# A change to a kernel

A Trainium2 kernel in raw Bass. Each change is traced through the code before it is run; then its result is given, and at the end why.

## The inputs

From the reference program:

~~~python
kernel_name = 'mk_adaln_attn_ffn_d1_seqx_r8_8ddb86'
~~~

The reference program's inputs, by name, type and shape:

~~~text
x: float32 [4, 256, 256]
fside_BxSxS_0: float32 [4, 256, 256]
cond_512: float32 [4, 64]
L0_cond_w: float32 [256]
L0_cond_u: float32 [256]
L0_attn_W_in: float32 [256, 256]
L0_attn_b_in: float32 [256]
L0_attn_W_gate: float32 [256, 256]
L0_attn_b_gate: float32 [256]
L0_attn_forget_lambda: float32 [256]
L0_cond2_w: float32 [256]
L0_cond2_u: float32 [256]
L0_ffn_w_router: float32 [8, 256]
L0_ffn_wg: float32 [8, 640, 256]
L0_ffn_wu: float32 [8, 640, 256]
L0_ffn_wd: float32 [8, 256, 640]
L0_ffn_sg: float32 [2, 640, 256]
L0_ffn_su: float32 [2, 640, 256]
L0_ffn_sd: float32 [2, 256, 640]
~~~

## The kernel

This version passes the check below. Parts that the changes do not touch are left out, as marked.

~~~python
from contextlib import ExitStack
import numpy as np
import concourse.bass as bass
from concourse import mybir
ALU = mybir.AluOpType
ACT = mybir.ActivationFunctionType
F32 = mybir.dt.float32
I32 = mybir.dt.int32
U32 = mybir.dt.uint32
AX_X = mybir.AxisListType.X
P = 128
B, T, C = 4, 256, 256
TD = 64
E, NSH, I = 8, 2, 640
CC = C // P
NTOK = B * T
TT = NTOK // P
TB = T // P
IC = I // P
GU = 2 * I
WCOLS = CC * GU + IC * C
DOWN = CC * GU
NTILES = 2 * TT + E - 1
NPAD = NTILES + 1
SEG = T + 1
W1 = CC * SEG + 1
BEFORE_PROJECT = 6
BEFORE_BETA = 8
NPAR = 7 * CC
RES = 4
ROW = C + 4
LIM = 30.0
EXP_LIM = float(np.exp(np.float32(LIM)))
def build(nc, ctx, xT, fT_d, cond, params, winT, wgateT, wrT, wall, slots, out):
    def sem(name):
        return ctx.enter_context(nc.semaphore(name))
    s_const_in = sem("const_in")
    s_f0_in = sem("f0_in")
    s_frest_in = sem("frest_in")
    s_x0_in = sem("x0_in")
    s_xrest_in = sem("xrest_in")
    s_attnw_in = sem("attnw_in")
    s_shared_in = sem("shared_in")
# ... lines 44 to 58 left out
    s_par3 = sem("par3")
    s_cond_s = sem("cond_s")
    s_cond_t = sem("cond_t")
    s_decay_f = sem("decay_f")
    s_sc_ok = sem("sc_ok")
    s_df = sem("df")
# ... lines 65 to 78 left out
    s_eu1 = sem("eu1")
    s_euv0 = sem("euv0")
    s_euv1 = sem("euv1")
    s_d0 = sem("d0")
    s_d1 = sem("d1")
    s_sc0 = sem("sc0")
    s_sc1 = sem("sc1")
    s_fb0 = sem("fb0")
    s_fb1 = sem("fb1")
    s_sum0 = sem("sum0")
    s_sum1 = sem("sum1")
    s_den0 = sem("den0")
    s_den1 = sem("den1")
    s_th0 = sem("th0")
    s_th1 = sem("th1")
    s_z0 = sem("z0")
    s_z1 = sem("z1")
    s_gate_r = sem("gate_r")
    s_gate_i = sem("gate_i")
    s_thr = sem("thr")
    s_thi = sem("thi")
    s_al = sem("al")
    s_sq = sem("sq")
    s_om = sem("om")
    s_beta = sem("beta")
    s_xb0 = sem("xb0")
    s_xb = sem("xb")
    s_h = sem("h")
    s_x1 = sem("x1")
    s_x2t = sem("x2t")
    s_lgt = sem("lgt")
# ... lines 110 to 159 left out
    def sb(name, shape, dt=F32):
        return ctx.enter_context(nc.sbuf_tensor("sb_" + name, shape, dt))
    WE = sb("weights", [P, E + NSH, WCOLS])
    Z1 = sb("z_first", [P, CC, T])
    X1T = sb("x1_t", [P, CC, T])
    X2T = sb("x2_t", [P, CC, T])
    XR = sb("x2_rows", [P, TT, ROW])
    IDENT2 = sb("ident_twice", [P, P])
    BASE = sb("base_rows", [P, TB, C])
    ACTS = sb("shared_act", [P, NSH, IC, T])
    TG = sb("tanh_gate", [P, 2, T])
    TGG = sb("gate_times_tanh", [P, 2, T])
    WIN = sb("w_in", [P, 2, CC, C])
    WR = sb("w_router", [P, CC, E])
    IDENT = sb("ident", [P, P])
    TRI = sb("tri", [P, P])
    ONES = sb("ones", [P, T])
    ZROW = sb("zero_row", [P, ROW])
    COND = sb("cond", [P, B, TD])
    PAR = sb("params", [P, 96])
    XS = sb("slot_rows", [P, 2, ROW])
    XST = sb("slot_x_t", [P, 2, CC, P])
    WT = sb("slot_weight", [P, NPAD])
    WM = sb("slot_weight_tmp", [P, NPAD])
    TK = sb("slot_token", [P, NPAD])
    TI = sb("slot_token_idx", [P, 2], U32)
    LG = sb("neg_logits", [P, TT, E])
    SC = sb("scores", [P, TT, E])
    MX = sb("top8", [P, TT, E])
    IX = sb("top8_idx", [P, TT, E], U32)
    IXF = sb("top2_idx", [P, 2, TT])
    OH = sb("onehot", [P, 2, TT, E])
    SEL = sb("chosen", [P, TT, E])
    TOT = sb("tile_totals", [P, E, TT])
    INC = sb("running_totals", [P, E, TT])
    POS = sb("positions", [P, E, TT])
    CMP = sb("compare", [P, NPAD, E])
    NT = sb("tiles_of_expert", [P, E])
    CT = sb("tiles_up_to", [P, E])
    ST = sb("first_slot", [P, E])
    SLF = sb("slot_f", [P, 2 * TT])
    SLI = sb("slot_idx", [P, 2 * TT], U32)
    EJF = sb("tile_expert", [P, NPAD])
    EJI = sb("tile_expert_i", [P, NPAD], I32)
    WS = sb("weight_sum", [P, TT])
    IOE = sb("iota_e", [P, TT, E])
    IO128 = sb("iota_128", [P, E, E])
    IOJ = sb("iota_tiles", [P, NPAD, E])
    MASK = sb("scan_mask", [P, E, TT])
    col = {}
    at = 0
    for name, n in (("w", 4), ("u", 4), ("bias", 4), ("lam", 2), ("hb", 4), ("ew", 4), ("dec0", 4),
                    ("sc", 2), ("lt", 2), ("ls", 2), ("ls2", 2), ("lp", 2), ("la", 2), ("lq", 2), ("lm", 2),
                    ("ct", 4), ("ctt", 4), ("df", 4), ("os", 4), ("op", 4), ("dec", 16), ("eps", 1), ("one", 1)):
        col[name] = (at, n)
        at += n
    assert at <= 96
    def par(name, i=0, n=None):
        a, k = col[name]
        return PAR[:, a + i:a + i + (k if n is None else n)]
    late = WE[:, RES:E, :].rearrange("p e n -> p (e n)")
    used = [0]
    def carve(region, at, n):
        a = at[0]
        at[0] += n
        return region[:, a:a + n]
    EK = carve(late, used, 2 * W1).rearrange("p (k w) -> p k w", k=2)
    EU = [carve(late, used, 2 * CC * T).rearrange("p (k n) -> p k n", k=2) for _ in range(2)]
    D = [carve(late, used, W1) for _ in range(2)]
    SF = carve(late, used, 2 * W1).rearrange("p (k w) -> p k w", k=2)
    SBK = carve(late, used, 2 * W1).rearrange("p (k w) -> p k w", k=2)
    TH = carve(late, used, CC * T)
    THR = carve(late, used, CC * T)
    THI = carve(late, used, CC * T)
    AL = carve(late, used, W1)
    XB = carve(late, used, W1)
    H = carve(late, used, W1)
    BT = THR
    assert used[0] <= (E - 1 - RES) * WCOLS
    XA = carve(late, used, CC * NTOK).rearrange("p (c n) -> p c n", c=CC)
    FA = carve(late, used, CC * NTOK).rearrange("p (c n) -> p c n", c=CC)
    assert used[0] <= (E - RES) * WCOLS
    used2 = [0]
    dead = WE[:, E, :]
    SG = carve(dead, used2, I)
    GA = carve(dead, used2, I)
    GAT = carve(dead, used2, I)
    YB = carve(dead, used2, 2 * C).rearrange("p (b n) -> p b n", b=2)
    def data(w1):
        return w1[:, 1:W1].rearrange("p (c t) -> p c t", c=CC)[:, :, 0:T]
    def two(a):
        return a.rearrange("p (c t) -> p c t", c=CC)
    PS = ctx.enter_context(nc.psum_tensor("ps", [P, 8, 512], F32))
    flat = PS[:, :, :].rearrange("p b n -> p (b n)")
# ... lines 254 to 257 left out
    LOGC = TB * E
    CUMC, TOTC = 64, 64 + TT * E
    block = ctx.enter_context(nc.Block())
    @block.sync
    def _(sp):
        rows = "(c p) n -> p c n"
        fv, xv = fT_d.rearrange(rows, p=P), xT.rearrange(rows, p=P)
        sp.dma_start(FA[:, :, 0:T], fv[:, :, 0:T]).then_inc(s_f0_in, 16)
        sp.dma_start(XA[:, :, 0:T], xv[:, :, 0:T]).then_inc(s_x0_in, 16)
        sp.dma_start(WIN[:, 0, :, :], winT.rearrange(rows, p=P)).then_inc(s_attnw_in, 16)
        sp.dma_start(WIN[:, 1, :, :], wgateT.rearrange(rows, p=P)).then_inc(s_attnw_in, 16)
        sp.dma_start(WR[:, :, :], wrT.rearrange(rows, p=P)).then_inc(s_attnw_in, 16)
        sp.dma_start(FA[:, :, T:], fv[:, :, T:]).then_inc(s_frest_in, 16)
        sp.dma_start(XA[:, :, T:], xv[:, :, T:]).then_inc(s_xrest_in, 16)
        for j in range(NSH):
            sp.dma_start(WE[:, E + j, :], wall[E + j]).then_inc(s_shared_in, 16)
        sp.wait_ge(s_zrow, 2)
        slot_v = slots.rearrange("(j p) c -> p j c", p=P)
        sp.dma_start(slot_v, ZROW[:, :].unsqueeze(1).to_broadcast([P, NPAD, ROW])).then_inc(s_slots_init, 16)
        sp.dma_start(out[NTOK:NTOK + P, :], ZROW[:, 0:C]).then_inc(s_out_stored, 16)
        for e in range(RES):
            sp.dma_start(WE[:, e, :], wall[e]).then_inc(s_early_in, 16)
        out_v = out[0:NTOK, :].rearrange("(b t p) c -> p b t c", b=B, p=P)
        with sp.Fori(1, B - 1) as n:
            sp.wait_ge(s_base, n)
            sp.dma_start(out_v[:, bass.ds(n - 1, 1), :, :], BASE[:, :, :].unsqueeze(1)).then_inc(s_out_stored, 16)
        sp.wait_ge(s_x1, B)
        sp.dma_start(WE[:, E - 1, :], wall[E - 1]).then_inc(s_late_in, 16)
        sp.wait_ge(s_z1, B)
        for e in range(RES, E - 1):
            sp.dma_start(WE[:, e, :], wall[e]).then_inc(s_late_in, 16)
        sp.wait_ge(s_base, B - 1)
        sp.dma_start(out_v[:, B - 2, :, :], BASE[:, :, :]).then_inc(s_out_stored, 16)
        sp.wait_ge(s_rows_done, 16 * 2 * TT)
        tiles = slots.rearrange("(j p) c -> p j c", p=P)
        xs = (s_xs_a, s_xs_b)
        for t in range(2):
            sp.dma_start(XS[:, t, :], tiles[:, t, :]).then_inc(xs[t], 16)
        sp.wait_ge(s_base, B)
        sp.dma_start(out_v[:, B - 1, :, :], BASE[:, :, :]).then_inc(s_out_stored, 16)
        with sp.Fori(1, NPAD // 2) as h:
            for p in range(2):
                t = sp.snap(2 * h + p)
                sp.wait_ge(s_xt_done, t - 1)
                sp.wait_ge(s_w_done, t - 1)
                sp.dma_start(XS[:, p:p + 1, :], tiles[:, bass.ds(t, 1), :]).then_inc(xs[p], 16)
    @block.gpsimd
    def _(pool):
# ... lines 306 to 309 left out
        g.memset(IDENT2[:, :], 0.0).then_inc(s_consts, 1)
        pool.wait_ge(s_consts, 4)
        g.affine_select(out=IDENT[:, :], in_=IDENT[:, :], compare_op=ALU.not_equal, fill=1.0, base=0,
                        pattern=[[-1, P]], channel_multiplier=1).then_inc(s_ident_ok, 1)
        g.affine_select(out=IDENT2[:, :], in_=IDENT2[:, :], compare_op=ALU.not_equal, fill=2.0, base=0,
                        pattern=[[-1, P]], channel_multiplier=1).then_inc(s_ident_ok, 1)
        g.affine_select(out=TRI[:, :], in_=TRI[:, :], compare_op=ALU.is_ge, fill=0.0, base=0,
                        pattern=[[1, P]], channel_multiplier=-1).then_inc(s_tri0, 1)
        exact = dict(allow_small_or_imprecise_dtypes=True)
        g.iota(ZROW[:, ROW - 1:ROW], [[0, 1]], base=NTOK, channel_multiplier=1, **exact).then_inc(s_zrow, 2)
        g.iota(XR[:, :, ROW - 1], [[P, TT]], base=0, channel_multiplier=1, **exact).then_inc(s_tokc, 1)
# ... lines 321 to 323 left out
        g.memset(MASK[:, :, :], 1.0).then_inc(s_seps, 1)
        pool.wait_ge(s_seps, 1)
        g.memset(MASK[:, :, 0:1], 0.0).then_inc(s_tri1, 1)
        pool.wait_ge(s_par3, 2)
        g.tensor_tensor(par("ls"), par("ls"), par("lt"), ALU.mult).then_inc(s_par3, 1)
        pool.wait_ge(s_par3, 3)
        g.tensor_tensor(par("ls2"), par("ls"), par("ls"), ALU.mult).then_inc(s_par3, 1)
        pool.wait_ge(s_par3, 4)
        g.tensor_scalar(par("lp"), par("ls2"), 1.0 / 17, 1.0 / 15, ALU.mult, ALU.add).then_inc(s_par3, 1)
        step = 5
        for k in (13, 11, 9, 7, 5, 3, 1):
            pool.wait_ge(s_par3, step)
            g.tensor_tensor(par("lp"), par("lp"), par("ls2"), ALU.mult).then_inc(s_par3, 1)
            pool.wait_ge(s_par3, step + 1)
            g.tensor_scalar(par("lp"), par("lp"), 1.0 / k, None, ALU.add).then_inc(s_par3, 1)
            step += 2
        pool.wait_ge(s_par3, step)
        g.tensor_tensor(par("lp"), par("lp"), par("ls"), ALU.mult).then_inc(s_par3, 1)
        pool.wait_ge(s_par3, step + 1)
        g.tensor_scalar(par("lp"), par("lp"), -8.0, None, ALU.mult).then_inc(s_par3, 1)
        g.tensor_scalar(par("lm"), par("lam"), 0.0, -4.0, ALU.max, ALU.mult).then_inc(s_par3, 1)
        pool.wait_ge(s_par3, step + 3)
        g.tensor_tensor(par("sc"), par("lp"), par("lm"), ALU.add).then_inc(s_sc_ok, 1)
        pool.wait_ge(s_sl_done, 1)
        pool.wait_ge(s_xrc, 1)
        pool.wait_ge(s_xr, B)
        pool.wait_ge(s_slots_init, 16)
        for k in range(2):
            for tt in range(TT):
                j = k * TT + tt
                g.indirect_dma_start(slots, bass.IndirectOffsetOnAxis(SLI[:, j:j + 1], axis=0),
                                     XR[:, tt, :], None).then_inc(s_rows_done, 16)
        def accumulate(t, p, first=False):
            pool.wait_ge(s_y_done, t + 1)
            if not first:
                pool.wait_ge(s_acc, 16 * t)
            pool.sem_inc(s_turn, 1)
            pool.wait_ge(s_out_stored, 16 * (B + 1))
            g.indirect_dma_start(out, bass.IndirectOffsetOnAxis(TI[:, p:p + 1], axis=0), YB[:, p, :],
                                 None, compute_op=ALU.add).then_inc(s_acc, 16)
        accumulate(0, 0, first=True)
        with pool.Fori(0, NTILES // 2) as h:
            for k in range(2):
                accumulate(2 * h + (1 + k), (1 + k) % 2)
        pool.wait_ge(s_acc, 16 * NTILES)
    def tokens(tile, n):
        return tile[:, :, n * T:(n + 1) * T] if isinstance(n, int) else tile[:, :, bass.ds(n * T, T)]
    def first(n):
        return isinstance(n, int) and n == 0
    def column(name, n, i=0):
        a, _ = col[name]
        return PAR[:, a + i + n:a + i + n + 1] if isinstance(n, int) else PAR[:, bass.ds(n + (a + i), 1)]
    @block.scalar
    def _(act):
        a = nc.scalar
        act.dma_start(PAR[:, 0:NPAR], params).then_inc(s_const_in, 16)
        act.dma_start(COND[:, :, :], cond.partition_broadcast(P)).then_inc(s_const_in, 16)
        def keys(n, n1):
            act.wait_ge(s_kmin, n1)
            a.activation(data(EK[:, 0, :]), data(EK[:, 1, :]), ACT.Exp).then_inc(s_ek, 1)
        def decays(n, n1, L):
            for cc in range(CC):
                last = a.activation(D[L][:, 1 + cc * SEG:1 + cc * SEG + T], ONES[:, :], ACT.Copy,
                                    scale=column("dec", n, (L * CC + cc) * B))
            last.then_inc((s_d0, s_d1)[L], 1)
        def exp_uk(n, n1, L):
            for cc in range(CC):
                last = a.activation(EU[L][:, 0, cc * T:(cc + 1) * T], tokens(FA, n)[:, cc, :], ACT.Exp,
                                    bias=par("u", L * CC + cc, 1))
            last.then_inc((s_eu0, s_eu1)[L], 1)
        def next_keys(n, n1):
            n2 = n + 2 if isinstance(n, int) else act.snap(n + 2)
            keys(n1, n2)
            decays(n1, n2, 0)
            exp_uk(n1, n2, 0)
        def tanh_x(n, n1):
            if first(n):
                act.wait_ge(s_x0_in, 16)
            else:
                act.wait_ge(s_xrest_in, 16)
            a.activation(two(TH), tokens(XA, n), ACT.Tanh, scale=0.5).then_inc(s_th0, 1)
        def invert(n, n1, L):
            act.wait_ge((s_den0, s_den1)[L], n1)
            if L == 1:
                act.wait_ge(s_xb0, n1)
            a.activation(Z1[:, :, :], two(EU[L][:, 0, :]), ACT.Ln).then_inc((s_ln0, s_ln1)[L], 1)
            act.wait_ge((s_ln0, s_ln1)[L], n)
            a.activation(Z1[:, :, :], Z1[:, :, :], ACT.Exp, scale=-1.0).then_inc((s_rc0, s_rc1)[L], 1)
        def gates(n, n1):
            act.wait_ge(s_gate_r, n1)
# ... lines 414 to 423 left out
            for cc in range(CC):
                last = a.activation(THI[:, cc * T:(cc + 1) * T], psI[:, cc * T:(cc + 1) * T], ACT.Tanh,
                                    scale=0.5, bias=par("hb", cc, 1))
            last.then_inc(s_thi, 1)
            act.wait_ge(s_al, n1)
            a.activation(two(BT), data(AL), ACT.Square).then_inc(s_sq, 1)
            act.wait_ge(s_sq, n1)
            a.activation(BT, BT, ACT.Identity, scale=-1.0, bias=par("one")).then_inc(s_om, 1)
        def beta(n, n1):
            act.wait_ge(s_om, n1)
            a.activation(BT, BT, ACT.Sqrt, bias=par("eps")).then_inc(s_beta, 1)
        def tanh_x1(n, n1):
            act.wait_ge(s_x1, n1)
            a.activation(two(TH), X1T[:, :, :], ACT.Tanh, scale=0.5).then_inc(s_th1, 1)
        def rows(n, n1):
            act.wait_ge(s_x2t, n1)
            dst = XR[:, 2 * n:2 * n + 2, 0:C] if isinstance(n, int) else XR[:, bass.ds(2 * n, 2), 0:C]
            a.copy(dst, psR.rearrange("p (t c) -> p t c", t=TB)).then_inc(s_xr, 1)
        def base_rows(m, m1):
            act.wait_ge(s_down_done, m1)
            act.wait_ge(s_out_stored, 16 * m1)
            a.activation(BASE[:, :, :].rearrange("p t c -> p (t c)"), psB, ACT.Copy,
                         scale=0.5).then_inc(s_base, 1)
        def tanh_gate(m, c):
            act.wait_ge(s_gu_done, m * (NSH * IC) + (c + 1))
            if c >= 2:
                act.wait_ge(s_act_done, m * (NSH * IC) + (c - 1))
            a.activation(TG[:, c % 2, :], PS[:, c % 4, 0:T], ACT.Tanh, scale=0.5).then_inc(s_tg_done, 1)
        act.wait_ge(s_const_in, 32)
        a.activation(par("ew"), par("w"), ACT.Exp).then_inc(s_par0, 1)
        act.wait_ge(s_par0, 1)
        a.activation(par("dec0"), par("ew"), ACT.Exp, scale=-1.0).then_inc(s_par1, 1)
        keys(0, 1)
        act.wait_ge(s_cond_s, 1)
        a.activation(par("ctt"), par("ct"), ACT.Tanh, scale=0.5).then_inc(s_cond_t, 1)
        act.wait_ge(s_thr_lam, 1)
        a.activation(par("lt"), par("la"), ACT.Exp, scale=-1.0).then_inc(s_par2, 1)
        act.wait_ge(s_decay_f, 1)
        act.wait_ge(s_ones_ok, 1)
        decays(0, 1, 0)
        exp_uk(0, 1, 0)
        decays(0, 1, 1)
        exp_uk(0, 1, 1)
        tanh_x(0, 1)
        act.wait_ge(s_sc_ok, 1)
        gates(0, 1)
        beta(0, 1)
        tanh_x1(0, 1)
        next_keys(0, 1)
        def batch(n, n1, m, last):
            rows(m, n)
# ... lines 475 to 489 left out
            if last:
                act.wait_ge(s_lg, B)
                a.activation(SC[:, :, :], LG[:, :, :], ACT.Exp).then_inc(s_r_e, 1)
            else:
                next_keys(n, n1)
            base_rows(m, n)
        with act.Fori(1, B - 1) as n:
            n1 = act.snap(n + 1)
            batch(n, n1, act.snap(n - 1), False)
        batch(B - 1, B, B - 2, True)
        rows(B - 1, B)
        for c in range(NSH * IC):
            tanh_gate(B - 1, c)
        def slot_x(t, p):
            act.wait_ge(s_xt_done, t + 1)
            act.wait_ge(s_at_done, t - 1)
            act.wait_ge(s_up_done, t - 1)
            a.copy(XST[:, p, :, :].rearrange("p c n -> p (c n)"), psX).then_inc(s_xst_done, 1)
        def silu(t, p, first):
            act.wait_ge(s_gate_done, t + 1)
            if not first:
                act.wait_ge(s_ga_done, t)
            a.activation(SG, psGU[p][:, 0:I], ACT.Silu).then_inc(s_sg_done, 1)
        def act_t(t):
            act.wait_ge(s_at_done, t + 1)
            a.copy(GAT, psA).then_inc(s_att_done, 1)
# ... lines 516 to 518 left out
        base_rows(B - 1, B)
        silu(0, 0, True)
        with act.Fori(0, NTILES // 2) as h:
            for k in range(2):
# ... lines 523 to 525 left out
                slot_x(t + 1, 1 - p)
                silu(t, p, False)
        act_t(NTILES - 1)
    @block.vector
    def _(dve):
        v = nc.vector
        for row in (EK[:, 0, :], EK[:, 1, :], D[0], D[1], AL, XB):
            v.memset(row[:, 0:W1:SEG], 0.0)
        v.memset(par("eps"), 1e-6)
        v.memset(par("one"), 1.0)
        v.memset(ONES[:, :], 1.0).then_inc(s_ones_ok, 1)
        def key_min(n, n1):
            dve.wait_ge(s_f0_in if first(n) else s_frest_in, 16)
            v.tensor_scalar(data(EK[:, 1, :]), tokens(FA, n), LIM, None, ALU.min).then_inc(s_kmin, 1)
        key_min(0, 1)
        dve.wait_ge(s_const_in, 32)
        v.scalar_tensor_tensor(par("la"), par("lam"), -1.0, par("lam"), ALU.mult, ALU.max).then_inc(s_thr_lam, 1)
        v.tensor_reduce(par("ct"), COND[:, :, :], AX_X, ALU.add).then_inc(s_cond_s, 1)
        v.tensor_scalar(par("hb"), par("bias"), 0.5, None, ALU.mult)
        dve.wait_ge(s_cond_t, 1)
        v.tensor_scalar(par("df"), par("ctt"), 0.25, 0.75, ALU.mult, ALU.add).then_inc(s_df, 1)
        v.tensor_scalar(par("os"), par("ctt"), -0.05, -0.45, ALU.mult, ALU.add)
        v.tensor_scalar(par("op"), par("ctt"), 0.05, 0.45, ALU.mult, ALU.add)
        dve.wait_ge(s_df, 1)
        dve.wait_ge(s_par1, 1)
        for lc in range(2 * CC):
            last = v.tensor_scalar(par("dec", lc * B, B), par("df"), par("dec0", lc, 1), None, ALU.mult)
        last.then_inc(s_decay_f, 1)
        dve.wait_ge(s_par2, 1)
        v.tensor_scalar(par("lq"), par("lt"), 2.0, None, ALU.add).then_inc(s_par3, 1)
        dve.wait_ge(s_par3, 1)
        v.reciprocal(par("ls"), par("lq")).then_inc(s_par3, 1)
        def keys(n, n1):
            dve.wait_ge(s_ek, n1)
            v.tensor_tensor(data(EK[:, 1, :]), data(EK[:, 0, :]), tokens(FA, n), ALU.mult).then_inc(s_ekv, 1)
        def euk_v(n, n1, L):
            dve.wait_ge((s_eu0, s_eu1)[L], n1)
            v.scalar_tensor_tensor(two(EU[L][:, 1, :]), two(EU[L][:, 0, :]), EXP_LIM, tokens(FA, n), ALU.min,
                                   ALU.mult).then_inc((s_euv0, s_euv1)[L], 1)
        def scans(n, n1, L, back):
            if not back:
                dve.wait_ge((s_d0, s_d1)[L], n1)
                dve.wait_ge(s_ekv, n1)
            for k in range(2):
                if back:
                    last = v.tensor_tensor_scan(SBK[:, k, ::-1], D[L][:, ::-1], EK[:, k, ::-1], 0.0,
                                                ALU.mult, ALU.add)
                else:
                    last = v.tensor_tensor_scan(SF[:, k, :], D[L], EK[:, k, :], 0.0, ALU.mult, ALU.add)
            if back:
                last.then_inc((s_sc0, s_sc1)[L], 1)
        def sums(n, n1, L):
            dve.wait_ge((s_sc0, s_sc1)[L], n1)
            for cc in range(CC):
                a0 = 1 + cc * SEG
                last = v.scalar_tensor_tensor(SF[:, :, a0:a0 + T], SBK[:, :, a0 + 1:a0 + 1 + T], D[L][:, a0:a0 + 1],
                                              SF[:, :, a0:a0 + T], ALU.mult, ALU.add)
            last.then_inc((s_fb0, s_fb1)[L], 1)
            dve.wait_ge((s_fb0, s_fb1)[L], n1)
            dve.wait_ge((s_euv0, s_euv1)[L], n1)
            v.scalar_tensor_tensor(two(EU[L][:, 0, :]), two(EU[L][:, 0, :]), EXP_LIM, data(SF[:, 0, :]), ALU.min,
                                   ALU.add).then_inc((s_sum0, s_sum1)[L], 1)
            v.tensor_tensor(two(EU[L][:, 1, :]), data(SF[:, 1, :]), two(EU[L][:, 1, :]),
                            ALU.add).then_inc((s_sum0, s_sum1)[L], 1)
            dve.wait_ge((s_sum0, s_sum1)[L], 2 * n + 1)
            v.tensor_scalar(EU[L][:, 0, :], EU[L][:, 0, :], 1e-8, None, ALU.max).then_inc((s_den0, s_den1)[L], 1)
        def gated(n, n1, L, dst, between=()):
            dve.wait_ge((s_rc0, s_rc1)[L], n1)
            dve.wait_ge((s_den0, s_den1)[L], n1)
            v.tensor_tensor(two(EU[L][:, 0, :]), two(EU[L][:, 0, :]), Z1[:, :, :],
                            ALU.mult).then_inc((s_t0, s_t1)[L], 1)
            dve.wait_ge((s_sum0, s_sum1)[L], 2 * n1)
            v.scalar_tensor_tensor(two(EU[L][:, 1, :]), two(EU[L][:, 1, :]), column("os", n), Z1[:, :, :],
                                   ALU.mult, ALU.mult).then_inc((s_nr0, s_nr1)[L], 1)
            for step in between[0:1]:
                step()
            dve.wait_ge((s_t0, s_t1)[L], n)
            dve.wait_ge((s_nr0, s_nr1)[L], n1)
            v.scalar_tensor_tensor(EU[L][:, 1, :], EU[L][:, 0, :], -2.0, EU[L][:, 1, :], ALU.add,
                                   ALU.mult).then_inc((s_zp0, s_zp1)[L], 1)
            for step in between[1:2]:
                step()
            for step in between[2:3]:
                step()
            dve.wait_ge((s_th0, s_th1)[L], n1)
            dve.wait_ge((s_zp0, s_zp1)[L], n)
            if L == 1:
                dve.wait_ge(s_gu_done, n * (NSH * IC))
            v.scalar_tensor_tensor(dst[:, :, :], two(TH), 1.0, two(EU[L][:, 1, :]), ALU.add,
                                   ALU.mult).then_inc((s_z0, s_z1)[L], 1)
        def attention(n, n1):
            dve.wait_ge(s_thi, n1)
            v.scalar_tensor_tensor(data(XB), two(THI), 1.0, Z1[:, :, :], ALU.add, ALU.mult).then_inc(s_xb0, 1)
            dve.wait_ge(s_xb0, n1)
            dve.wait_ge(s_beta, n1)
            v.scalar_tensor_tensor(data(XB), data(XB), 0.5, two(BT), ALU.mult, ALU.mult).then_inc(s_xb, 1)
            dve.wait_ge(s_xb, n1)
            v.tensor_tensor_scan(H, AL, XB, 0.0, ALU.mult, ALU.add).then_inc(s_h, 1)
            dve.wait_ge(s_h, n1)
            dve.wait_ge(s_x0_in if first(n) else s_xrest_in, 16)
            v.tensor_tensor(X1T[:, :, :], tokens(XA, n), data(H), ALU.add).then_inc(s_x1, 1)
        def neg_logits(n, n1):
            dve.wait_ge(s_lgt, n1)
            dst = LG[:, 2 * n:2 * n + 2, :] if isinstance(n, int) else LG[:, bass.ds(2 * n, 2), :]
            v.tensor_scalar(dst, psL[:, 0:LOGC].rearrange("p (t e) -> p t e", t=TB), -1.0, 88.0, ALU.mult,
                            ALU.min).then_inc(s_lg, 1)
        def shared_mul(m, c):
            dve.wait_ge(s_tg_done, m * (NSH * IC) + (c + 1))
            v.scalar_tensor_tensor(TGG[:, c % 2, :], TG[:, c % 2, :], 1.0, PS[:, c % 4, 0:T], ALU.add,
                                   ALU.mult).then_inc(s_tgg_done, 1)
        def shared_out(m, c):
            j, ic = divmod(c, IC)
            dve.wait_ge(s_tgg_done, m * (NSH * IC) + (c + 1))
            v.tensor_tensor(ACTS[:, j, ic, :], TGG[:, c % 2, :], PS[:, c % 4, T:2 * T],
                            ALU.mult).then_inc(s_act_done, 1)
        def shared_act(m, c):
            shared_mul(m, c)
            shared_out(m, c)
        def divided(L, dst):
            dve.wait_ge((s_den0, s_den1)[L], 1)
            v.reciprocal(dst[:, :, :], two(EU[L][:, 0, :])).then_inc((s_rc0, s_rc1)[L], 1)
            dve.wait_ge((s_rc0, s_rc1)[L], 1)
            dve.wait_ge((s_sum0, s_sum1)[L], 2)
            v.scalar_tensor_tensor(two(EU[L][:, 1, :]), two(EU[L][:, 1, :]), column("op", 0), dst[:, :, :],
                                   ALU.mult, ALU.mult).then_inc((s_nr0, s_nr1)[L], 1)
        def sigmoid_times(L, dst):
            dve.wait_ge((s_th0, s_th1)[L], 1)
            dve.wait_ge((s_nr0, s_nr1)[L], 1)
            v.scalar_tensor_tensor(dst[:, :, :], two(TH), 1.0, two(EU[L][:, 1, :]), ALU.add,
                                   ALU.mult).then_inc((s_z0, s_z1)[L], 1)
        def first_front():
            keys(0, 1)
            scans(0, 1, 0, False)
            scans(0, 1, 0, True)
            euk_v(0, 1, 0)
            sums(0, 1, 0)
            divided(0, Z1)
            sigmoid_times(0, Z1)
            scans(0, 1, 1, False)
            scans(0, 1, 1, True)
            euk_v(0, 1, 1)
            sums(0, 1, 1)
            divided(1, X2T)
            attention(0, 1)
            sigmoid_times(1, X2T)
        def front(n, n1, m):
            keys(n, n1)
            scans(n, n1, 0, False)
            scans(n, n1, 0, True)
            neg_logits(m, n)
            euk_v(n, n1, 0)
            sums(n, n1, 0)
            shared_act(m, 0)
            euk_v(n, n1, 1)
            gated(n, n1, 0, Z1, (lambda: shared_mul(m, 1), lambda: shared_out(m, 1)))
            scans(n, n1, 1, False)
            shared_act(m, 2)
            shared_act(m, 3)
            scans(n, n1, 1, True)
            shared_act(m, 4)
            shared_act(m, 5)
            sums(n, n1, 1)
            shared_act(m, 6)
            attention(n, n1)
            shared_act(m, 7)
            gated(n, n1, 1, X2T, (lambda: shared_mul(m, 8), lambda: shared_out(m, 8),
                                  lambda: shared_mul(m, 9)))
            shared_out(m, 9)
# ... lines 694 to 701 left out
        M = B - 1
        fl = "p t e -> p (t e)"
        dve.wait_ge(s_r_e, 1)
        v.tensor_scalar(SC[:, :, :], SC[:, :, :], 1.0, None, ALU.add).then_inc(s_r_e1, 1)
        dve.wait_ge(s_r_e1, 1)
        v.reciprocal(SC[:, :, :].rearrange(fl), SC[:, :, :].rearrange(fl)).then_inc(s_r_s, 1)
# ... lines 708 to 747 left out
        dve.wait_ge(s_r_cmp, 1)
        v.tensor_reduce(NT[:, :], CMP[:, 0:E, :], AX_X, ALU.add).then_inc(s_r_red, 1)
        dve.wait_ge(s_r_red, 1)
        v.tensor_tensor_scan(CT[:, :], ONES[:, 0:E], NT[:, :], 0.0, ALU.mult, ALU.add).then_inc(s_r_ct, 1)
# ... lines 752 to 763 left out
        dve.wait_ge(s_r_oh, 2)
        v.tensor_reduce(SLF[:, :], OH[:, :, :, :].rearrange("p k t e -> p (k t) e"), AX_X, ALU.add).then_inc(s_r_slot, 1)
        dve.wait_ge(s_r_slot, 2)
        v.tensor_copy(SLI[:, :], SLF[:, :]).then_inc(s_sl_done, 1)
        v.tensor_tensor(CMP[:, :, :], IOJ[:, :, :], CT[:, :].unsqueeze(1).to_broadcast([P, NPAD, E]),
                        ALU.is_ge).then_inc(s_r_ej, 1)
        dve.wait_ge(s_r_ej, 1)
        v.tensor_reduce(EJF[:, :], CMP[:, :, :], AX_X, ALU.add).then_inc(s_r_ejr, 1)
        dve.wait_ge(s_r_ejr, 1)
        v.tensor_scalar(EJF[:, :], EJF[:, :], float(E - 1), None, ALU.min).then_inc(s_r_ejm, 1)
        dve.wait_ge(s_r_ejm, 1)
        v.tensor_copy(EJI[:, :], EJF[:, :]).then_inc(s_ej_done, 1)
# ... lines 776 to 778 left out
        def weights(t, p, loads):
            dve.wait_ge(xs[p], loads)
            c1 = (slice(t, t + 1) if isinstance(t, int) else bass.ds(t, 1))
            v.tensor_scalar(WM[:, c1], XS[:, p, C:C + 1], EJF[:, c1], XS[:, p, C + 2:C + 3], ALU.is_equal,
                            ALU.mult).then_inc(s_w0_done, 1)
            v.tensor_copy(TK[:, c1], XS[:, p, C + 3:C + 4])
            dve.wait_ge(s_w0_done, t + 1)
            v.tensor_tensor(WT[:, c1], WM[:, c1], XS[:, p, C + 1:C + 2], ALU.add).then_inc(s_w_done, 1)
        def gate_up(t, p, first):
            dve.wait_ge(s_sg_done, t + 1)
            dve.wait_ge(s_up_done, t + 1)
            if not first:
                dve.wait_ge(s_at_done, t)
            v.tensor_tensor(GA, SG, psGU[p][:, I:2 * I], ALU.mult).then_inc(s_ga_done, 1)
        def weighted(t, p, wait_acc):
            dve.wait_ge(s_dn_done, t + 1)
            if wait_acc:
                dve.wait_ge(s_acc, 16 * (t - 1))
            c1 = (slice(t, t + 1) if isinstance(t, int) else bass.ds(t, 1))
            v.tensor_scalar(YB[:, p, :], psGU[p][:, GU:GU + C], WT[:, c1], None, ALU.mult)
            v.tensor_copy(TI[:, p:p + 1], TK[:, c1]).then_inc(s_y_done, 1)
        weights(0, 0, 16)
        gate_up(0, 0, True)
        for t in (1, 2):
            weights(t, t % 2, 16 * (t // 2 + 1))
# ... lines 804 to 814 left out
    def _(pe):
        mm = nc.tensor.matmul
        def project(n, n1):
            pe.wait_ge(s_z0, n1)
            if first(n):
                pe.wait_ge(s_attnw_in, 48)
            else:
                pe.wait_ge(s_xr, n)
            for g, ps, done in ((1, psR, s_gate_r), (0, psI, s_gate_i)):
                for ec in range(CC):
                    for dc in range(CC):
                        last = mm(ps[:, ec * T:(ec + 1) * T], WIN[:, g, dc, ec * P:(ec + 1) * P], Z1[:, dc, :],
                                  start=(dc == 0), stop=(dc == CC - 1))
                last.then_inc(done, 1)
        def to_rows(n, n1):
            pe.wait_ge(s_z1, n1)
            pe.wait_ge(s_thi, n1)
            for tt in range(TB):
                for cc in range(CC):
# ... lines 834 to 843 left out
        def x1_rows(n):
            if not first(n):
                pe.wait_ge(s_base, n)
            for tt in range(TB):
                for cc in range(CC):
                    mm(psB[:, tt * C + cc * P:tt * C + (cc + 1) * P], X1T[:, cc, tt * P:(tt + 1) * P],
                       IDENT2[:, :], start=(tt + cc == 0), stop=False)
        def shared_gate_up(m, chunks):
            for c in chunks:
                j, ic = divmod(c, IC)
                if c >= 4:
                    pe.wait_ge(s_act_done, m * (NSH * IC) + (c - 3))
                for g in range(2):
                    for hc in range(CC):
                        a0 = hc * GU + g * I + ic * P
                        last = mm(PS[:, c % 4, g * T:(g + 1) * T], WE[:, E + j, a0:a0 + P], X2T[:, hc, :],
                                  start=(hc == 0), stop=(hc == CC - 1))
                last.then_inc(s_gu_done, 1)
        def shared_down(m, experts, tiles=range(TB)):
            for j in experts:
                for tt in tiles:
                    for ic in range(IC):
                        if tt == 0:
                            pe.wait_ge(s_act_done, m * (NSH * IC) + (j * IC + ic + 1))
                        a0 = DOWN + ic * C
                        last = mm(psB[:, tt * C:(tt + 1) * C], ACTS[:, j, ic, tt * P:(tt + 1) * P],
                                  WE[:, E + j, a0:a0 + C], start=False,
                                  stop=(j + tt + ic == NSH + TB + IC - 3))
            if j + tt == NSH + TB - 2:
                last.then_inc(s_down_done, 1)
# ... lines 874 to 878 left out
        def batch(n, n1, m):
            shared_gate_up(m, range(BEFORE_PROJECT))
            project(n, n1)
            shared_gate_up(m, range(BEFORE_PROJECT, NSH * IC))
# ... lines 883 to 898 left out
        sel = SEL[:, :, :].rearrange("p t e -> p e t")
        mm(psL[:, CUMC:CUMC + TT * E], TRI[:, :], sel, start=True, stop=True)
        mm(psL[:, TOTC:TOTC + TT * E], ONES[:, 0:P], sel, start=True, stop=True).then_inc(s_r_cnt, 1)
        x1_rows(B - 1)
        shared_gate_up(B - 1, range(1, NSH * IC))
# ... lines 904 to 914 left out
        def expert(t):
            c1 = (slice(t, t + 1) if isinstance(t, int) else bass.ds(t, 1))
            return pe.value_load(EJI[0:1, c1], min_val=0, max_val=E - 1)
        def slot_x(t, p, loads):
            pe.wait_ge(xs[p], loads)
            pe.wait_ge(s_xst_done, t)
            for cc in range(CC):
                last = nc.tensor.transpose(psX[:, cc * P:(cc + 1) * P], XS[:, p, cc * P:(cc + 1) * P], IDENT[:, :])
            last.then_inc(s_xt_done, 1)
# ... lines 924 to 936 left out
        def act_t(t):
            pe.wait_ge(s_ga_done, t + 1)
            for ic in range(IC):
                last = nc.tensor.transpose(psA[:, ic * P:(ic + 1) * P], GA[:, ic * P:(ic + 1) * P], IDENT[:, :])
            last.then_inc(s_at_done, 1)
        def down(t, p):
            e = expert(t)
            pe.wait_ge(s_att_done, t + 1)
            for ic in range(IC):
                last = mm(psGU[p][:, GU:GU + C], GAT[:, ic * P:(ic + 1) * P],
                          wflat[:, bass.ds(e * WCOLS + (DOWN + ic * C), C)], start=(ic == 0), stop=(ic == IC - 1))
            last.then_inc(s_dn_done, 1)
        pe.wait_ge(s_act_done, B * NSH * IC)
        gate_up(0, 0, False)
        pe.wait_ge(s_base, B)
        pe.wait_ge(s_xst_done, 2)
# ... lines 953 to 957 left out
        with pe.Fori(1, NTILES // 2) as h:
            for k in range(2):
# ... lines 960 to 962 left out
                act_t(t - 1)
                gate_up(t, p, True)
                down(t - 1, 1 - p)
        act_t(NTILES - 1)
        down(NTILES - 1, (NTILES - 1) % 2)
def kernel(x, fside_BxSxS_0, cond_512, L0_cond_w, L0_cond_u, L0_attn_W_in, L0_attn_b_in, L0_attn_W_gate,
           L0_attn_b_gate, L0_attn_forget_lambda, L0_cond2_w, L0_cond2_u, L0_ffn_w_router, L0_ffn_wg,
           L0_ffn_wu, L0_ffn_wd, L0_ffn_sg, L0_ffn_su, L0_ffn_sd):
    import concourse.bacc as bacc
    from concourse.bass_utils import run_bass_kernel_spmd
    def arr(a):
        return np.ascontiguousarray(np.asarray(a))
    def columns(*vectors):
        return arr(np.concatenate([arr(v).reshape(CC, P).T for v in vectors], axis=1))
    def weights(g, u, d):
        g, u, d = arr(g), arr(u), arr(d)
        n = g.shape[0]
        gu = np.concatenate([g.transpose(0, 2, 1), u.transpose(0, 2, 1)], axis=2)
        gu = gu.reshape(n, CC, P, GU).transpose(0, 2, 1, 3).reshape(n, P, CC * GU)
        dn = d.transpose(0, 2, 1).reshape(n, IC, P, C).transpose(0, 2, 1, 3).reshape(n, P, IC * C)
        return np.concatenate([gu, dn], axis=2)
    arrays = {
        "xT": arr(arr(x).reshape(NTOK, C).T),
        "fT": arr(arr(fside_BxSxS_0).reshape(NTOK, C).T),
        "cond": arr(cond_512),
        "params": columns(L0_cond_w, L0_cond2_w, L0_cond_u, L0_cond2_u, L0_attn_b_in, L0_attn_b_gate,
                          L0_attn_forget_lambda),
        "winT": arr(arr(L0_attn_W_in).T),
        "wgateT": arr(arr(L0_attn_W_gate).T),
        "wrT": arr(arr(L0_ffn_w_router).T),
        "wall": arr(np.concatenate([weights(L0_ffn_wg, L0_ffn_wu, L0_ffn_wd),
                                    weights(L0_ffn_sg, L0_ffn_su, L0_ffn_sd)], axis=0)),
    }
    nc = bacc.Bacc("TRN2", target_bir_lowering=False, num_devices=1)
    args = {k: nc.dram_tensor(k, a.shape, mybir.dt.from_np(a.dtype), kind="ExternalInput").ap()
            for k, a in arrays.items()}
    slots = nc.dram_tensor("slots", [NPAD * P, ROW], F32, kind="Internal").ap()
    out = nc.dram_tensor("out", [NTOK + P, C], F32, kind="ExternalOutput").ap()
    with ExitStack() as ctx:
        build(nc, ctx, args["xT"], args["fT"], args["cond"], args["params"], args["winT"], args["wgateT"],
              args["wrT"], args["wall"], slots, out)
    r = run_bass_kernel_spmd(nc, [arrays], core_ids=[0])
    return r.results[0]["out"][0:NTOK].reshape(B, T, C)
~~~

## The check

Each version is built for the chip and then run in the instruction-level simulator with its race detector on. The run must end, and the outputs must be finite and agree with the reference within bounds. A version can fail by a data race, a semaphore race, a deadlock, NaN or inf, wrong values, a read of memory that it has not written, or a refusal by the build. The simulator fills memory that was never written with NaN and refuses most reads of bytes that still belong to an earlier tile.

## Change 1, to the kernel above

~~~diff
--- before.py
+++ after.py
@@ -31,7 +31,7 @@
 ROW = C + 4
 LIM = 30.0
 EXP_LIM = float(np.exp(np.float32(LIM)))
-def build(nc, ctx, xT, fT_d, cond, params, winT, wgateT, wrT, wall, slots, out):
+def build(nc, ctx, xT, fT_d, params, winT, wgateT, wrT, wall, slots, out):
     def sem(name):
         return ctx.enter_context(nc.semaphore(name))
     s_const_in = sem("const_in")
@@ -175,8 +175,8 @@
     TRI = sb("tri", [P, P])
     ONES = sb("ones", [P, T])
     ZROW = sb("zero_row", [P, ROW])
-    COND = sb("cond", [P, B, TD])
-    PAR = sb("params", [P, 96])
+    PARIN = sb("params_in", [P, NPAR + B * TD])
+    PAR = sb("params", [P, 84])
     XS = sb("slot_rows", [P, 2, ROW])
     XST = sb("slot_x_t", [P, 2, CC, P])
     WT = sb("slot_weight", [P, NPAD])
@@ -213,10 +213,15 @@
                     ("ct", 4), ("ctt", 4), ("df", 4), ("os", 4), ("op", 4), ("dec", 16), ("eps", 1), ("one", 1)):
         col[name] = (at, n)
         at += n
-    assert at <= 96
+        if name == "lam":
+            assert at == NPAR
+            at = 0
+            COL_IN = dict(col)
+    assert at <= 84
+    COND = PARIN[:, NPAR:].rearrange("p (b t) -> p b t", b=B)
     def par(name, i=0, n=None):
         a, k = col[name]
-        return PAR[:, a + i:a + i + (k if n is None else n)]
+        return (PARIN if name in COL_IN else PAR)[:, a + i:a + i + (k if n is None else n)]
     late = WE[:, RES:E, :].rearrange("p e n -> p (e n)")
     used = [0]
     def carve(region, at, n):
@@ -344,6 +349,14 @@
         g.tensor_scalar(par("lm"), par("lam"), 0.0, -4.0, ALU.max, ALU.mult).then_inc(s_par3, 1)
         pool.wait_ge(s_par3, step + 3)
         g.tensor_tensor(par("sc"), par("lp"), par("lm"), ALU.add).then_inc(s_sc_ok, 1)
+        for L in range(2):
+            pool.wait_ge((s_fb0, s_fb1)[L], 1)
+            pool.wait_ge((s_euv0, s_euv1)[L], 1)
+            g.tensor_tensor(two(EU[L][:, 1, :]), data(SF[:, 1, :]), two(EU[L][:, 1, :]),
+                            ALU.add).then_inc((s_sum0, s_sum1)[L], 1)
+        pool.wait_ge(s_thi, 1)
+        pool.wait_ge(s_z0, 1)
+        g.scalar_tensor_tensor(data(XB), two(THI), 1.0, Z1[:, :, :], ALU.add, ALU.mult).then_inc(s_xb0, 1)
         pool.wait_ge(s_sl_done, 1)
         pool.wait_ge(s_xrc, 1)
         pool.wait_ge(s_xr, B)
@@ -376,8 +389,7 @@
     @block.scalar
     def _(act):
         a = nc.scalar
-        act.dma_start(PAR[:, 0:NPAR], params).then_inc(s_const_in, 16)
-        act.dma_start(COND[:, :, :], cond.partition_broadcast(P)).then_inc(s_const_in, 16)
+        act.dma_start(PARIN[:, :], params).then_inc(s_const_in, 16)
         def keys(n, n1):
             act.wait_ge(s_kmin, n1)
             a.activation(data(EK[:, 0, :]), data(EK[:, 1, :]), ACT.Exp).then_inc(s_ek, 1)
@@ -449,19 +461,20 @@
             if c >= 2:
                 act.wait_ge(s_act_done, m * (NSH * IC) + (c - 1))
             a.activation(TG[:, c % 2, :], PS[:, c % 4, 0:T], ACT.Tanh, scale=0.5).then_inc(s_tg_done, 1)
-        act.wait_ge(s_const_in, 32)
+        act.wait_ge(s_const_in, 16)
         a.activation(par("ew"), par("w"), ACT.Exp).then_inc(s_par0, 1)
         act.wait_ge(s_par0, 1)
         a.activation(par("dec0"), par("ew"), ACT.Exp, scale=-1.0).then_inc(s_par1, 1)
-        keys(0, 1)
         act.wait_ge(s_cond_s, 1)
         a.activation(par("ctt"), par("ct"), ACT.Tanh, scale=0.5).then_inc(s_cond_t, 1)
+        keys(0, 1)
         act.wait_ge(s_thr_lam, 1)
         a.activation(par("lt"), par("la"), ACT.Exp, scale=-1.0).then_inc(s_par2, 1)
         act.wait_ge(s_decay_f, 1)
         act.wait_ge(s_ones_ok, 1)
         decays(0, 1, 0)
         exp_uk(0, 1, 0)
+        act.wait_ge(s_decay_f, 2)
         decays(0, 1, 1)
         exp_uk(0, 1, 1)
         tanh_x(0, 1)
@@ -538,19 +551,20 @@
             dve.wait_ge(s_f0_in if first(n) else s_frest_in, 16)
             v.tensor_scalar(data(EK[:, 1, :]), tokens(FA, n), LIM, None, ALU.min).then_inc(s_kmin, 1)
         key_min(0, 1)
-        dve.wait_ge(s_const_in, 32)
+        dve.wait_ge(s_const_in, 16)
+        v.tensor_reduce(par("ct"), COND[:, :, :], AX_X, ALU.add).then_inc(s_cond_s, 1)
         v.scalar_tensor_tensor(par("la"), par("lam"), -1.0, par("lam"), ALU.mult, ALU.max).then_inc(s_thr_lam, 1)
-        v.tensor_reduce(par("ct"), COND[:, :, :], AX_X, ALU.add).then_inc(s_cond_s, 1)
         v.tensor_scalar(par("hb"), par("bias"), 0.5, None, ALU.mult)
         dve.wait_ge(s_cond_t, 1)
         v.tensor_scalar(par("df"), par("ctt"), 0.25, 0.75, ALU.mult, ALU.add).then_inc(s_df, 1)
-        v.tensor_scalar(par("os"), par("ctt"), -0.05, -0.45, ALU.mult, ALU.add)
-        v.tensor_scalar(par("op"), par("ctt"), 0.05, 0.45, ALU.mult, ALU.add)
         dve.wait_ge(s_df, 1)
         dve.wait_ge(s_par1, 1)
         for lc in range(2 * CC):
             last = v.tensor_scalar(par("dec", lc * B, B), par("df"), par("dec0", lc, 1), None, ALU.mult)
-        last.then_inc(s_decay_f, 1)
+            if lc % CC == CC - 1:
+                last.then_inc(s_decay_f, 1)
+        v.tensor_scalar(par("os"), par("ctt"), -0.05, -0.45, ALU.mult, ALU.add)
+        v.tensor_scalar(par("op"), par("ctt"), 0.05, 0.45, ALU.mult, ALU.add)
         dve.wait_ge(s_par2, 1)
         v.tensor_scalar(par("lq"), par("lt"), 2.0, None, ALU.add).then_inc(s_par3, 1)
         dve.wait_ge(s_par3, 1)
@@ -574,7 +588,7 @@
                     last = v.tensor_tensor_scan(SF[:, k, :], D[L], EK[:, k, :], 0.0, ALU.mult, ALU.add)
             if back:
                 last.then_inc((s_sc0, s_sc1)[L], 1)
-        def sums(n, n1, L):
+        def sums(n, n1, L, both=True):
             dve.wait_ge((s_sc0, s_sc1)[L], n1)
             for cc in range(CC):
                 a0 = 1 + cc * SEG
@@ -585,8 +599,9 @@
             dve.wait_ge((s_euv0, s_euv1)[L], n1)
             v.scalar_tensor_tensor(two(EU[L][:, 0, :]), two(EU[L][:, 0, :]), EXP_LIM, data(SF[:, 0, :]), ALU.min,
                                    ALU.add).then_inc((s_sum0, s_sum1)[L], 1)
-            v.tensor_tensor(two(EU[L][:, 1, :]), data(SF[:, 1, :]), two(EU[L][:, 1, :]),
-                            ALU.add).then_inc((s_sum0, s_sum1)[L], 1)
+            if both:
+                v.tensor_tensor(two(EU[L][:, 1, :]), data(SF[:, 1, :]), two(EU[L][:, 1, :]),
+                                ALU.add).then_inc((s_sum0, s_sum1)[L], 1)
             dve.wait_ge((s_sum0, s_sum1)[L], 2 * n + 1)
             v.tensor_scalar(EU[L][:, 0, :], EU[L][:, 0, :], 1e-8, None, ALU.max).then_inc((s_den0, s_den1)[L], 1)
         def gated(n, n1, L, dst, between=()):
@@ -616,6 +631,8 @@
         def attention(n, n1):
             dve.wait_ge(s_thi, n1)
             v.scalar_tensor_tensor(data(XB), two(THI), 1.0, Z1[:, :, :], ALU.add, ALU.mult).then_inc(s_xb0, 1)
+            recurrence(n, n1)
+        def recurrence(n, n1):
             dve.wait_ge(s_xb0, n1)
             dve.wait_ge(s_beta, n1)
             v.scalar_tensor_tensor(data(XB), data(XB), 0.5, two(BT), ALU.mult, ALU.mult).then_inc(s_xb, 1)
@@ -658,15 +675,16 @@
             scans(0, 1, 0, False)
             scans(0, 1, 0, True)
             euk_v(0, 1, 0)
-            sums(0, 1, 0)
+            sums(0, 1, 0, both=False)
             divided(0, Z1)
             sigmoid_times(0, Z1)
+            dve.wait_ge(s_sum0, 2)
             scans(0, 1, 1, False)
             scans(0, 1, 1, True)
             euk_v(0, 1, 1)
-            sums(0, 1, 1)
+            sums(0, 1, 1, both=False)
             divided(1, X2T)
-            attention(0, 1)
+            recurrence(0, 1)
             sigmoid_times(1, X2T)
         def front(n, n1, m):
             keys(n, n1)
@@ -984,9 +1002,10 @@
     arrays = {
         "xT": arr(arr(x).reshape(NTOK, C).T),
         "fT": arr(arr(fside_BxSxS_0).reshape(NTOK, C).T),
-        "cond": arr(cond_512),
-        "params": columns(L0_cond_w, L0_cond2_w, L0_cond_u, L0_cond2_u, L0_attn_b_in, L0_attn_b_gate,
-                          L0_attn_forget_lambda),
+        "params": arr(np.concatenate([
+            columns(L0_cond_w, L0_cond2_w, L0_cond_u, L0_cond2_u, L0_attn_b_in, L0_attn_b_gate,
+                    L0_attn_forget_lambda),
+            np.broadcast_to(arr(cond_512).reshape(1, B * TD), (P, B * TD))], axis=1)),
         "winT": arr(arr(L0_attn_W_in).T),
         "wgateT": arr(arr(L0_attn_W_gate).T),
         "wrT": arr(arr(L0_ffn_w_router).T),
@@ -999,7 +1018,7 @@
     slots = nc.dram_tensor("slots", [NPAD * P, ROW], F32, kind="Internal").ap()
     out = nc.dram_tensor("out", [NTOK + P, C], F32, kind="ExternalOutput").ap()
     with ExitStack() as ctx:
-        build(nc, ctx, args["xT"], args["fT"], args["cond"], args["params"], args["winT"], args["wgateT"],
+        build(nc, ctx, args["xT"], args["fT"], args["params"], args["winT"], args["wgateT"],
               args["wrT"], args["wall"], slots, out)
     r = run_bass_kernel_spmd(nc, [arrays], core_ids=[0])
     return r.results[0]["out"][0:NTOK].reshape(B, T, C)
~~~

### Trace

1. The diff, hunk by hunk.
 - `build` loses `cond`.
 - `COND` and the 96-column `PAR` become `PARIN` [P, NPAR + B*TD] and `PAR` [P, 84].
 - The column map restarts at 0 after `lam`; `COND` becomes a view of `PARIN`; `par` picks the tensor by name.
 - gpsimd gains two `tensor_tensor` on `EU[L][:, 1]` and `SF[:, 1]` (`s_sum0`/`s_sum1`), and one `scalar_tensor_tensor` into `XB` (`s_xb0`).
 - Scalar: one parameter DMA, `s_const_in` 16; `keys(0, 1)` moves after `ctt`; new wait `s_decay_f` 2.
 - Vector: `s_const_in` 16; `ct` moves first; `s_decay_f` is incremented twice; `os` and `op` move later.
 - `sums` gets `both`; `attention` is split into itself and `recurrence`; `first_front` uses `both=False`, a new `s_sum0` 2 wait, and `recurrence(0, 1)`.
 - Host: `params` carries the broadcast cond.

2. Column map. `w` 4, `u` 4, `bias` 4, `lam` 2 give 14, and NPAR = 7*2 = 14, so the assert holds. After the reset: `hb`, `ew`, `dec0` end at 12; eight pairs from `sc` to `lm` end at 28; `ct`, `ctt`, `df`, `os`, `op` end at 48; `dec` ends at 64; `eps` and `one` end at 66, below 84. Does `column`, which always indexes `PAR`, meet an input name? Its printed uses are `dec`, `os` and `op`, all in `PAR`. `par("w")`, `par("u")`, `par("bias")` and `par("lam")` go to `PARIN`. Closed.

3. Input DMA. `PARIN` has 14 + 256 = 270 columns. The host concatenates [128, 14] with [128, 256], the same shape. `COND` rearranges 256 columns as (4, 64), matching `cond.reshape(1, B*TD)`. One DMA adds 16, and scalar and vector both wait for 16. SBUF changes by 14 - 12 = 2 columns per partition, 8 bytes.

4. Startup order between scalar and vector. Scalar waits for `s_cond_s` 1 before `keys(0, 1)`. Vector reaches the `ct` reduce after `key_min` and `s_const_in`, neither of which needs `keys`. It then waits for `s_cond_t`, which scalar supplies before `keys`. `s_par1` also comes earlier on scalar. No cycle.

5. Split decays. `lc` 0, 1 write `dec` columns 0..7, and at `lc` = 1 comes increment 1; `lc` 2, 3 write 8..15, then increment 2. `decays(0, 1, 0)` reads columns 0 and 4 after value 1; `decays(0, 1, 1)` reads 8 and 12 after value 2. Both increments come from one in-order vector queue, so each value has one meaning. `os` and `op` are followed by `lq`, whose `s_par3` increment vector waits on, and long before `divided` reads `op`. `hb` stands before the decay increments that scalar waits for. Closed.

6. gpsimd sum, L = 0: its inputs. It waits for `s_fb0` 1, carried by the last of the two `sums` instructions that write `SF`, and `s_euv0` 1, carried by the write of `EU[0][:, 1]`. All operands are SBUF, so the Trainium skill's ban on gpsimd access to PSUM is not touched. Could `SF[:, 1]` be overwritten by `scans(0, 1, 1, False)` while gpsimd reads it? `dve.wait_ge(s_sum0, 2)` stands before those scans, and `divided` also waits for 2. That needs both additions. Closed. For L = 1, `divided(1, X2T)` waits for `s_sum1` 2 before `front` rewrites `SF`.

7. gpsimd sum: what its increment does to other waits. In `sums(0, 1, 0, both=False)` vector issues `EU[0][:, 0] = min(..) + SF[:, 0]` with `.then_inc(s_sum0, 1)`, then
 `dve.wait_ge((s_sum0, s_sum1)[L], 2 * n + 1)`
 which is `wait_ge(s_sum0, 1)`, then `tensor_scalar(EU[L][:, 0, :], ..., 1e-8, None, ALU.max)` in place on that result. Before the change both increments came from vector, the `EU[:, 0]` one first, so value 1 always meant the denominator had been written. Now gpsimd also adds 1 to `s_sum0`. Is its increment ordered after vector's first, or after vector's wait? gpsimd waits only for `s_fb0` 1 and `s_euv0` 1. Both are complete before vector's denominator add starts, as vector waits for the same two values. So the two adds run side by side.

8. Values for L = 0. `s_sum0` starts at 0. Schedule one: vector's add finishes, 1; the wait passes correctly; gpsimd brings 2. Schedule two: gpsimd finishes first, 1; the same wait passes while vector's add may still be in flight; the max then reads `EU[0][:, 0]` without its producer having been waited for. The skill's vector page states that the pipeline drain does not make a same-engine read-after-write safe, so queue order does not close this. Does relative speed close it? The skill gives gpsimd as about twice slower for two-input elementwise work, so schedule one is the likely timing, but a duration is no ordering edge.

9. The same for L = 1: `s_sum1` receives one increment from each engine, after `s_fb1` 1 and `s_euv1` 1, and vector waits for 1. Same ambiguity. For later batches `both` is True: `sums(1, 2, L)` starts with the semaphore at 2, established by vector's own wait for 2 in `divided`, and waits for 3, which only its first add can supply. So the fault is limited to batch 0.

10. `XB`. gpsimd waits for `s_thi` 1 and `s_z0` 1; `Z1` then holds the result of `sigmoid_times(0, Z1)`. `recurrence(0, 1)` waits for `s_xb0` 1, now supplied only by gpsimd. Does scalar rewrite `Z1` early? `invert(1, 2, 0)` waits for `s_den0` 2, which vector reaches only after `recurrence(0, 1)`. The `XB` memset touches columns 0, 257 and 514, while `data(XB)` covers the others. In batch 1 vector increments `s_xb0` to 2 after 1 was observed. Part of `gates` is left out. The Trainium skill does not say whether gpsimd takes a `scalar_tensor_tensor`; no printed line refuses it.

11. Deadlock on gpsimd. `s_sc_ok` is incremented before the new waits, so scalar can go on to `gates`. The sums need only vector progress, and vector's new wait for 2 needs gpsimd past `s_par3`, whose vector parts were issued before `first_front`. No cycle in the printed lines.

12. Weighing. Layout, startup, `SF` reuse and `XB` close. What remains is the wait for 1 on `s_sum0` and `s_sum1` in batch 0, which either engine's unordered increment can meet. The ambiguity exists in the ordering graph on every schedule, whereas wrong bytes would need gpsimd to win. The forecast is a semaphore race reported first at `s_sum0`; a refusal of the new gpsimd instruction is the smaller alternative.

Verdict before the run: it fails with a semaphore race (chance of passing: 8 in 100).

### Result

The version was refused by the build.

~~~text
ValueError: I-194: Engine Pool is invalid for TensorScalarPtr instruction. Must be DVE. A scalar_tensor_tensor runs only on the Vector engine (DVE), and the compiler refuses the program. Use nc.vector.scalar_tensor_tensor
  line 1021, in kernel: build(nc, ctx, args["xT"], args["fT"], args["params"], args["winT"], args["wgateT"],
  line 309, in build: @block.gpsimd
  line 359, in _: g.scalar_tensor_tensor(data(XB), two(THI), 1.0, Z1[:, :, :], ALU.add, ALU.mult).then_inc(s_xb0, 1)
~~~

## Trying a fix

The build refuses gpsimd's `g.scalar_tensor_tensor(data(XB), two(THI), 1.0, Z1[:, :, :], ALU.add, ALU.mult)`: message I-194 says that this TensorScalarPtr instruction must run on DVE. Lines 1021 and 309 are only the callers; line 359 is the instruction that the change added. To keep the work on gpsimd, a repair has to form the product from an add of 1.0 and a `tensor_tensor`, with a wait or an explicit drain between them. `s_xb0` must still rise by 1 only, since `recurrence(0, 1)` waits for 1. `s_par3` stands at `step + 3` = 22, which gpsimd has already waited for, so 23 can order the pair. Steps 7 to 9 found a second fault that the refusal hid: the increments of `s_sum0` and `s_sum1` are unordered. gpsimd has to wait for vector's first increment.

~~~diff
--- before.py
+++ after.py
@@ -353,9 +353,12 @@
             pool.wait_ge((s_fb0, s_fb1)[L], 1)
             pool.wait_ge((s_euv0, s_euv1)[L], 1)
+            pool.wait_ge((s_sum0, s_sum1)[L], 1)
             g.tensor_tensor(two(EU[L][:, 1, :]), data(SF[:, 1, :]), two(EU[L][:, 1, :]),
                             ALU.add).then_inc((s_sum0, s_sum1)[L], 1)
         pool.wait_ge(s_thi, 1)
         pool.wait_ge(s_z0, 1)
-        g.scalar_tensor_tensor(data(XB), two(THI), 1.0, Z1[:, :, :], ALU.add, ALU.mult).then_inc(s_xb0, 1)
+        g.tensor_scalar(data(XB), two(THI), 1.0, None, ALU.add).then_inc(s_par3, 1)
+        pool.wait_ge(s_par3, step + 4)
+        g.tensor_tensor(data(XB), data(XB), Z1[:, :, :], ALU.mult).then_inc(s_xb0, 1)
         pool.wait_ge(s_sl_done, 1)
         pool.wait_ge(s_xrc, 1)
~~~

Both replacement instructions have forms that gpsimd already uses, and `s_xb0` keeps its counts. gpsimd's increment of each sum semaphore now follows vector's first, so value 1 means that the denominator was written, and value 2 still needs both adds. Vector's first add needs nothing from gpsimd's sum for the same `L`, so no cycle appears. The risks are a left-out use of `s_par3` above 22 and a fault in the change's other reorderings; both look small. Chance of passing: 87 in 100.

The patched version passed the check.

The pass confirms that the two-instruction product builds and that the version as a whole checks clean; the patched version was not run on a chip. The refusal is cured. Neither edit of the patch was tested alone, so the race on the sums is not proven by a run. "gpsimd has to wait for vector's first increment" is too strong: a separate numerator semaphore would also do. Nor does the product have to start from an add of 1.0: `THI` times `Z1`, plus `Z1`, gives it with two `tensor_tensor` instructions and a wait between them. The chosen wait gives up the overlap of the two adds.

## Why change 1 failed

The rule is that a `scalar_tensor_tensor` runs only on the Vector engine, and it comes from the build's message. Shapes, memories and waits play no part in it. In the kernel before the change the same expression stood, in the printed lines, only in `attention`, issued through `v`, and that engine made it legal; the change gave batch 0's copy to gpsimd.

For the sums, an increment that a wait did not count is safe when it is ordered after the wait or after the increments that the wait counted. Before the change, vector's queue gave that order.

On a chip. The build refuses this version, so no program exists and nothing reaches a chip.

The trace in hindsight. Step 10 reached the right instruction and let it go with "no printed line refuses it", and step 12 ranked a refusal below the semaphore finding. The code gave a warning. Every `scalar_tensor_tensor` in the printed passing kernel is issued through `v`, while gpsimd's printed compute uses only `memset`, `affine_select`, `iota`, `tensor_tensor` and `tensor_scalar`. That pattern suggests the rule, and only the message states it. A build refusal also comes before any race check, so step 12's order was wrong even with both faults present. Step 12 also counted `XB` among the points that close, although gpsimd's write of `XB` is the refused instruction.

The finding of steps 7 to 9 stands on the code, but no run shows it: the failing version stopped at the build, and the patched version mends both faults at once.

To carry over. When a change moves an instruction to another engine, check first that this engine accepts that instruction kind; by the message, `scalar_tensor_tensor` is accepted on Vector only. Then check whether each semaphore it increments still has a single meaning at every waited value.
